# A change to a kernel

A Trainium2 kernel in Tile for eight cores. Each change is traced through the code before it is run; then its result is given, and at the end why.

## The inputs

From the reference program:

~~~python
kernel_name = 'mk_flamingo_gated_d1_seqx_r4_896e5e'
~~~

The reference program's inputs, by name, type and shape, before any split over the cores:

~~~text
x: bfloat16 [32, 256, 256]
ctx_1024: bfloat16 [32, 256, 256]
g_xattn: bfloat16 [1]
g_ffn: bfloat16 [1]
L0_xattn_Wq: bfloat16 [256, 256]
L0_xattn_bq: bfloat16 [256]
L0_xattn_Wk: bfloat16 [256, 256]
L0_xattn_bk: bfloat16 [256]
L0_xattn_Wv: bfloat16 [256, 256]
L0_xattn_bv: bfloat16 [256]
L0_xattn_Wo: bfloat16 [256, 256]
L0_xattn_bo: bfloat16 [256]
L0_ffn_w_gate: bfloat16 [768, 256]
L0_ffn_w_up: bfloat16 [768, 256]
L0_ffn_w_down: bfloat16 [256, 768]
~~~

## The kernel

This version passes the check below. Lines that stand in the diff are not repeated here, as marked.

~~~python
import numpy as np
import ml_dtypes
import concourse.bass as bass
from concourse import mybir
from concourse.kernels.custom_comms.operand import get_peer_info
from concourse.libnrt import PhysicalAddress, logical_to_physical_core_id
F32 = mybir.dt.float32
BF = mybir.dt.bfloat16
I16 = mybir.dt.int16
U16 = mybir.dt.uint16
I8 = mybir.dt.int8
ALU = mybir.AluOpType
ACTF = mybir.ActivationFunctionType
AX = mybir.AxisListType
G8 = [list(range(8))]
W = 178
QMAX = 32767.0
def input_shard_spec():
    c = ("core_a", "core_b", "hbm")
    return {"x": (c, None, None), "ctx_1024": (c, None, None), "L0_ffn_w_gate": (c, None), "L0_ffn_w_up": (c, None), "L0_ffn_w_down": (None, c)}
def _consts():
    bf = ml_dtypes.bfloat16
    p = np.arange(128)
    ident = np.eye(128)
    perm = np.zeros((128, 128))
    perm[p, p ^ 8] = 1.0
    inv = 1.0 / 10000.0 ** (np.arange(0, 16, 2) / 16.0)
    f = np.arange(256)[:, None] * inv[None, :]
    emb = np.concatenate([f, f], -1)
    cos, sin = np.cos(emb).T, np.sin(emb).T
    sin = sin * np.where(np.arange(16) < 8, -1.0, 1.0)[:, None]
    cos, sin = np.tile(cos, (8, 1)), np.tile(sin, (8, 1))
    j = np.arange(W)
    m0 = (np.abs(p[:, None] - j[None]) <= 50)
    m1 = (np.abs(p[:, None] + 50 - j[None]) <= 50)
    mneg = np.where(np.concatenate([m0, m1], 1), 0.0, -240000.0)
# ... lines 37 to 43 stand in the diff
def kernel(tc, ins, outs):
    nc = tc.nc
    V, S, P, T = nc.vector, nc.scalar, nc.gpsimd, nc.tensor
    out = outs[0]
    pid = nc.sync.partition_id()
    big_np, f32_np = _consts()
    cb_d = nc.inline_tensor(big_np, name="cbig")
    cf_d = nc.inline_tensor(f32_np, name="cf32")
    NB = big_np.shape[1]
    with tc.sbuf_pool(name="c", bufs=1) as cp, tc.sbuf_pool(name="w", bufs=3) as wp, tc.psum_pool(name="ps", bufs=1) as pp:
        n = [0]
        def bigps(dt=F32, cols=1024):
            n[0] += 1
            return pp.tile([128, cols], dt, name=f"b{n[0]}", tag="big", bufs=3)
        def sps(shape, dt=F32):
            n[0] += 1
            return pp.tile(shape, dt, name=f"s{n[0]}", tag="g", bufs=2)
        table = [None, None]
        def act(o, i, f, **kw):
            r = S.activation(o, i, f, **kw)
            tc.add_manual_dep(r.ins, table[0].ins.name, mybir.DependencyInfo(mybir.DependencyClass.NoSync, mybir.DependencyReason.DATA), reason="act table")
            table[1] = r
            return r
        def load_table(name):
            r = S.preload_act_table_set(name)
            if table[1] is not None:
                tc.add_manual_dep(r.ins, table[1].ins.name, mybir.DependencyInfo(mybir.DependencyClass.NoSync, mybir.DependencyReason.DATA), reason="act table")
            table[0] = r
        g2 = cp.tile([128, 2], BF, name="g2")
        xt = cp.tile([128, 8, 256], BF, name="xt")
        ct = cp.tile([128, 8, 256], BF, name="ct", tag="L2")
        wn = cp.tile([128, 4, 2, 256], BF, name="wn")
        cb = cp.tile([128, NB], BF, name="cb")
        cf = cp.tile([128, 130], F32, name="cf")
        b6 = cp.tile([6, 128], BF, name="b6")
        bo = cp.tile([128, 256], BF, name="bo")
        wff = cp.tile([128, 704], BF, name="wff")
        def lw(i, k):
            nc.scalar.dma_start(out=wn[:, i], in_=ins["L0_xattn_" + k].rearrange("(c p) f -> p c f", p=128))
        def lx(dst, k, h):
            nc.sync.dma_start(out=dst[:, 4 * h : 4 * h + 4], in_=ins[k][2 * h : 2 * h + 2].rearrange("b (h p) f -> p (b h) f", p=128))
        lx(xt, "x", 0)
        lw(0, "Wk")
        nc.sync.dma_start(out=cb[:, 0:256], in_=cb_d[:, 0:256])
        lw(1, "Wq")
        lx(ct, "ctx_1024", 0)
        for i, k in enumerate(("bk", "bq", "bv")):
            nc.gpsimd.dma_start(out=b6[2 * i : 2 * i + 2, :], in_=ins["L0_xattn_" + k].rearrange("(c p) -> c p", p=128))
        nc.sync.dma_start(out=cb[:, 256:], in_=cb_d[:, 256:])
        lw(2, "Wv")
        nc.sync.dma_start(out=cf[:], in_=cf_d[:, :])
        lx(xt, "x", 1)
        lx(ct, "ctx_1024", 1)
        lw(3, "Wo")
        load_table("natural_log_exp_and_others")
        vp = cp.tile([128, 8, 8, 2, 32], BF, name="vp", tag="L1")
        V.memset(vp[:], 0.0)
        V.memset(wff[96:128, 0:512], 0.0)
        for i, k in enumerate(("g_xattn", "g_ffn")):
            nc.gpsimd.dma_start(out=g2[:, i : i + 1], in_=ins[k][:].partition_broadcast(128))
        nc.gpsimd.dma_start(out=bo[:], in_=ins["L0_xattn_bo"][:].partition_broadcast(128))
        for i, k in enumerate(("w_gate", "w_up")):
            nc.gpsimd.dma_start(out=wff[0:96, i * 256 : i * 256 + 256], in_=ins["L0_ffn_" + k][:, :])
        nc.gpsimd.dma_start(out=wff[:, 512:704].rearrange("p (c f) -> p c f", f=96), in_=ins["L0_ffn_w_down"].rearrange("(c p) f -> p c f", p=128))
        ident, perm = cb[:, 0:128], cb[:, 128:256]
        tab = cb[:, 256:768].rearrange("p (v f) -> p v f", v=2)
        mneg = cb[:, 768 : 768 + 2 * W]
        ones2 = cb[:, 768 + 2 * W : 768 + 2 * W + 64].rearrange("p (a b) -> p a b", a=2)
        mask = cb[:, 832 + 2 * W : 832 + 4 * W]
        identf, me = cf[:, 0:128], cf[:, 128:130]
        onesf = cp.tile([1, 128], F32, name="onesf")
        V.memset(onesf[:], 1.0)
        wT = cp.tile([128, 4, 2, 2, 256], BF, name="wT")
        def wtrans(i, eng):
            nv = 2 if i < 2 else 1
            ps = sps([128, nv * 512], BF)
            for v in range(nv):
                for kc in range(2):
                    for oc in range(2):
                        o = v * 512 + kc * 256 + oc * 128
                        T.transpose(ps[:, o : o + 128], wn[:, i, oc, kc * 128 : kc * 128 + 128], perm if v else ident)
            eng(wT[:, i, 0:nv].rearrange("p v k f -> p (v k f)"), ps[:])
        cT = cp.tile([128, 2, 1024], BF, name="cT", tag="L4")
        xT = cp.tile([128, 2, 1024], BF, name="xT")
        def trans_half(src, dst, h, eng):
            ps = sps([128, 2, 512], BF)
            for kc in range(2):
# ... lines 131 to 137 stand in the diff
            rs = cp.tile([128, nt], F32, name=f"rs{n[0]}")
            for t in range(nt):
# ... lines 140 to 147 stand in the diff
        wtrans(0, S.copy)
        trans_half(ct, cT, 0, S.copy)
        layernorm(xt, xn, 0, 4)
        wtrans(1, V.tensor_copy)
        bps = sps([128, 6], BF)
        T.transpose(bps[:], b6[:], ident[0:6, 0:6])
        bcol = cp.tile([128, 6], BF, name="bcol")
        V.tensor_copy(bcol[:], bps[:])
        bps2 = sps([128, 8])
        T.matmul(bps2[:, 0:4], lhsT=ident, rhs=bcol[:, 0:4], start=True, stop=True)
# ... lines 158 to 166 stand in the diff
            hs = slice(h * 512, h * 512 + 512)
            ps = bigps()
# ... lines 169 to 180 stand in the diff
            d = dst[:, blk, hs]
            last_add[0] = V.tensor_add(d.rearrange("p (a b) -> p a b", a=2), t[:, 0], t[:, 1])
            if i == 0:
                for par in range(2):
                    (P if h else V).tensor_scalar(out=kE[:, par, blk, hs], in0=d, scalar1=me[:, par : par + 1], scalar2=1.0, op0=ALU.mult, op1=ALU.mult)
        def vproj(t0):
            ps = sps([128, 2, 256])
            for t in range(2):
                for kc in range(2):
                    T.matmul(ps[:, t], lhsT=cT[:, kc, (t0 + t) * 128 : (t0 + t) * 128 + 128], rhs=wT[:, 2, 0, kc], start=kc == 0, stop=kc == 1)
            p5 = ps[:].rearrange("p t (a b d) -> p t a b d", b=2, d=16)
            for par in range(2):
# ... lines 193 to 198 stand in the diff
                on_pe = par == 0 or b >= 2
                for rg in range(4 if on_pe else 0):
                    o = (rg % 2) * 512
                    T.matmul(tiles[rg // 2][:, o : o + 2 * W], lhsT=ident, rhs=mneg, start=True, stop=False, skip_group_check=True)
                for kt in range(2):
                    for rg in range(4):
                        o = (rg % 2) * 512 + kt * W
                        T.matmul(
                            tiles[rg // 2][:, o : o + W],
                            lhsT=kE[32 * rg : 32 * rg + 32, par, blk, b * 256 + kt * 128 : b * 256 + kt * 128 + 128],
                            rhs=qT[32 * rg : 32 * rg + 32, blk, b * 256 + kt * 78 : b * 256 + kt * 78 + W],
# ... lines 210 to 219 stand in the diff
            for par in range(2):
                for kt in range(2):
                    for vd in range(2):
                        for rg in range(4):
                            T.matmul(
                                pv[32 * rg : 32 * rg + 32, vd * 256 + kt * 78 : vd * 256 + kt * 78 + W],
                                lhsT=ones2[:, par] if vd else vp[:, b * 2 + kt, blk * 4 + rg, par],
                                rhs=pex[b, blk, par, rg // 2][:, rg % 2, kt * W : kt * W + W],
                                start=(par == 0 and kt == 0 and vd == 0),
                                stop=(par == 1 and kt == 1 and vd == 1),
# ... lines 230 to 239 stand in the diff
        x1 = cp.tile([128, 8, 256], F32, name="x1")
# ... lines 241 to 247 stand in the diff
                for blk in range(2):
# ... lines 249 to 255 stand in the diff
            ps = sps([128, 2, 256], BF)
            for kc in range(2):
                for u in range(2):
                    T.transpose(ps[:, kc, u * 128 : u * 128 + 128], xn2[:, t + u, kc * 128 : kc * 128 + 128], ident)
            S.copy(xnT[:, :, b * 256 : b * 256 + 256], ps[:])
        qk(0, 0, 0, True)
        qk(0, 0, 1, True)
        trans_half(xn, xT, 0, V.tensor_copy)
        qk(1, 0, 0, True)
        wtrans(2, S.copy)
        qk(1, 0, 1, True)
        scores(0, 0)
        vproj(0)
        layernorm(xt, xn, 4, 4)
        trans_half(ct, cT, 1, V.tensor_copy)
        scores(0, 1)
        vproj(2)
        e2 = cp.tile([128, 2], F32, name="e2")
        V.tensor_scalar(out=e2[:], in0=g2[:], scalar1=2.0, scalar2=60.0, op0=ALU.mult, op1=ALU.min)
        act(e2[:], e2[:], ACTF.Exp)
        V.tensor_scalar_add(e2[:], e2[:], 1.0)
        V.reciprocal(e2[:], e2[:])
        V.tensor_scalar(out=th[:], in0=e2[:], scalar1=-2.0, scalar2=1.0, op0=ALU.mult, op1=ALU.add)
        pvs(0, 0)
        trans_half(xn, xT, 1, V.tensor_copy)
        qk(0, 1, 0, True)
        scores(1, 0)
        pvs(0, 1)
        wtrans(3, V.tensor_copy)
        ps = sps([128, 256])
        for kc in range(2):
            T.matmul(ps[:], lhsT=bcol[:, 4 + kc : 5 + kc].to_broadcast([128, 128]), rhs=wT[:, 3, 0, kc], start=kc == 0, stop=kc == 1)
        V.tensor_tensor(out=tbo[:], in0=ps[:], in1=bo[:], op=ALU.add)
        V.tensor_scalar(out=tbo[:], in0=tbo[:], scalar1=th[:, 0:1], scalar2=None, op0=ALU.mult)
        P.tensor_tensor(out=xb[:], in0=xt[:], in1=tbo[:].unsqueeze(1).to_broadcast([128, 8, 256]), op=ALU.add)
        qk(1, 1, 0, True)
        scores(1, 1)
        pvs(1, 0)
        qk(0, 1, 1, True)
        oproj(0)
        vproj(4)
        scores(2, 0)
        pvs(1, 1)
        qk(1, 1, 1, True)
        xtrans(0)
        oproj(1)
        sblk = cp.tile([128, 22], F32, name="sblk")
        sinv = cp.tile([128, 22], F32, name="sinv")
        wq8 = cp.tile([128, 22, 32], I8, name="wq8")
        wdq = cp.tile([128, 704], BF, name="wdq")
        w3 = wff[:].rearrange("p (b k) -> p b k", k=32)
        first = V.tensor_reduce(out=sblk[:], in_=w3, axis=AX.X, op=ALU.max, apply_absolute_value=True)
        V.tensor_scalar(out=sblk[:], in0=sblk[:], scalar1=1.0 / 7.0, scalar2=1e-12, op0=ALU.mult, op1=ALU.max)
        V.reciprocal(sinv[:], sblk[:])
        V.tensor_tensor(out=wq8[:], in0=w3, in1=sinv[:].unsqueeze(2).to_broadcast([128, 22, 32]), op=ALU.mult)
        V.tensor_tensor(out=wdq[:].rearrange("p (b k) -> p b k", k=32), in0=wq8[:], in1=sblk[:].unsqueeze(2).to_broadcast([128, 22, 32]), op=ALU.mult)
        tc.add_manual_dep(first.ins, last_add[0].ins.name, mybir.DependencyInfo(mybir.DependencyClass.NoSync, mybir.DependencyReason.DATA), reason="order")
        vproj(6)
        scores(2, 1)
        pvs(2, 0)
        xtrans(1)
        scores(3, 0)
        pvs(2, 1)
        sgu_w = cp.tile([128, 4, 96], BF, name="sgu_w")
        sd_w = cp.tile([16, 1536], BF, name="sd_w")
        wgu = cp.tile([128, 4, 8, 96], BF, name="wgu")
        wdT = cp.tile([128, 6, 256], BF, name="wdT")
        ps = sps([128, 4, 96], BF)
        for i in range(4):
            T.transpose(ps[:, i], wdq[0:96, i * 128 : i * 128 + 128], ident[0:96, 0:96])
        V.tensor_copy(sgu_w[:], ps[:])
        for hf in range(2):
            ps = sps([16, 768], BF)
            for c in range(3):
                for oc in range(2):
                    o = 512 + oc * 96
                    T.transpose(ps[:, c * 256 + oc * 128 : c * 256 + oc * 128 + 128], wdq[:, o : o + 96].rearrange("p (j c) -> p c j", c=6)[:, 3 * hf + c], ident)
            V.tensor_copy(sd_w[:, hf * 768 : hf * 768 + 768], ps[:])
        wd2 = wdT[:].rearrange("p c f -> p (c f)")
        with tc.collective(replica_groups=G8, shared_outs=[wgu[:], wd2], sems=2) as cc:
            r1, r2 = cc.sems
            i1 = cc.remote_dma_broadcast_einops(wgu[:], sgu_w[:], remote_sem=r1, repeat="R p a f -> S p a R f")
            i2 = cc.remote_dma_broadcast_einops(wd2, sd_w[:], remote_sem=r2, repeat="R j f -> S (R j) f")
            cc.wait_inc(r1, i1, acquire=[wgu[:]])
            cc.wait_inc(r2, i2, acquire=[wd2])
        oproj(2)
        scores(3, 1)
        pvs(3, 0)
        pvs(3, 1)
        oproj(3)
        xtrans(2)
        load_table("exp_and_others")
        xtrans(3)
        def after(x, y):
            tc.add_manual_dep(x.ins, y.ins.name, mybir.DependencyInfo(mybir.DependencyClass.NoSync, mybir.DependencyReason.DATA), reason="order")
        def gsend(loc, k):
            nm = f"gm{n[0]}"
            n[0] += 1
            ev = cp.tile([128, 8, k], F32, name=nm + "e")
            lm = cp.tile([128, k], F32, name=nm + "l")
            with tc.collective(replica_groups=G8, shared_outs=[ev[:]], sems=1) as cc:
                (recv,) = cc.sems
                inc = cc.remote_dma_broadcast_einops(ev[:], loc[:], remote_sem=recv, repeat="R p f -> S p R f")
                cc.wait_inc(recv, inc, acquire=[ev[:]])
# ... lines 360 to 365 stand in the diff
            for i in range(k):
                T.transpose(ps[:, i], lm[:, i : i + 1], identf)
            V.tensor_reduce(out=row[:], in_=ps[:], axis=AX.X, op=ALU.max)
# ... lines 369 to 403 stand in the diff
                for h in range(2):
                    T.matmul(ps[:, h * 512 : h * 512 + 512], lhsT=wgu[:, i * 2 + kc].rearrange("p r f -> p (r f)").rearrange("p (m c) -> p c m", c=6)[:, c], rhs=xq[:, kc, h * 512 : h * 512 + 512], start=kc == 0, stop=kc == 1)
            S.copy(gb[:, i, c], ps[:])
# ... lines 407 to 479 stand in the diff
        g_u = gsend(redmax(stm[1][:], "l4"), 1)
        for c in range(3, 6):
# ... lines 482 to 505 stand in the diff
                act(uq[:, c], gb[:, 1, c], ACTF.Identity, scale=cu[:])
            else:
                P.tensor_scalar(out=uq[:, c], in0=gb[:, 1, c], scalar1=cu[:], scalar2=1.0, op0=ALU.mult, op1=ALU.mult)
        def product(c):
            V.tensor_tensor(out=pb[:, c], in0=hq[:, c], in1=uq[:, c], op=ALU.mult)
# ... lines 511 to 523 stand in the diff
        for c in range(3):
            uquant(c)
        for c in range(3):
            hquant(c + 3)
            product(c)
            uquant(c + 3)
        for c in range(3, 6):
# ... lines 531 to 537 stand in the diff
        V.tensor_tensor(out=co[:], in0=fp[:], in1=iso[:], op=ALU.mult)
        V.tensor_tensor(out=to[:], in0=so[:], in1=th[:, 1:2], op=ALU.mult)
        oi = hb[:].bitcast(I16)
        oq = cp.tile([128, 6, 1024], BF, name="oq", tag="L1")
        res = cp.tile([128, 8, 256], BF, name="res", tag="L3")
        every = cp.tile([128, 4, 8, 2, 256], BF, name="every", tag="L5")
        for t in range(4):
            hs = slice(t * 256, t * 256 + 256)
            for c in (0, 3):
                V.tensor_scalar(out=oi[:, c : c + 3, hs], in0=pb[:, c : c + 3, hs], scalar1=co[:], scalar2=None, op0=ALU.mult)
            S.copy(oq[:, 0:3, hs], oi[:, 0:3, hs])
            V.tensor_copy(oq[:, 3:6, hs], oi[:, 3:6, hs])
            for u in range(2):
                ps = sps([128, 256])
                for i, c in enumerate((3, 4, 5, 0, 1, 2)):
                    T.matmul(ps[:], lhsT=oq[:, c, (2 * t + u) * 128 : (2 * t + u) * 128 + 128], rhs=wdT[:, c], start=i == 0, stop=i == 5)
                V.scalar_tensor_tensor(out=res[:, 2 * t + u], in0=ps[:], scalar=to[:], in1=x1[:, 2 * t + u], op0=ALU.mult, op1=ALU.add)
        with tc.collective(replica_groups=G8, shared_outs=[every[:]], sems=4) as cc:
            for arm in tc.SwitchCoreId([mybir.EngineType.Pool], n=256):
                rank = arm.logical % 8
                phys = [PhysicalAddress.from_phys(logical_to_physical_core_id(arm.logical - rank + r, arm.node_id_4), node_id=arm.node_id_4) for r in range(8)]
                if rank:
                    info = get_peer_info(phys[rank], phys[0])
                    for t in range(4):
                        cc.remote_dma(every[:, t, rank], res[:, 2 * t : 2 * t + 2], remote_sem=cc.sems[t], pid=info.peer_pid, routing_id=info.peer_routing_id, dma_engine_mask=info.peer_dma_mask)
                else:
                    cc.wait_entry_barrier(synchronizes=[every[:]])
                    total = sum(get_peer_info(phys[r], phys[0]).peer_dma_mask.bit_count() for r in range(1, 8))
                    for t in range(4):
                        cc.wait_inc(cc.sems[t], total, acquire=[every[:, t]])
        with tc.If(pid == 0):
            for t in range(4):
                nc.sync.dma_start(out=out[t].rearrange("(h p) f -> p h f", p=128), in_=res[:, 2 * t : 2 * t + 2])
                for h in range(2):
                    nc.sync.dma_start(out=out[:, :, :].rearrange("(r t) (h p) f -> t h p r f", t=4, p=128)[t, h, :, 1:8], in_=every[:, t, 1:8, h])
~~~

## The check

Each version is built for the chip and then run in the instruction-level simulator with its race detector on. The run must end, and the outputs must be finite and agree with the reference within bounds. A version can fail by a data race, a semaphore race, a deadlock, NaN or inf, wrong values, a read of memory that it has not written, or a refusal by the build. The simulator fills memory that was never written with NaN and refuses most reads of bytes that still belong to an earlier tile. Tile gives a tile its slot at its first write; tiles of one tag take their slots in the order in which the code first writes them, while other ready work may be reordered; a deadlock over slots is found when the kernel is built. The race detector takes semaphore waits and drains, with what follows from them, as order. Queue order serves between TensorE's matmuls and transposes, except in the row-tile case below; on another engine it does not order a compute instruction's write after an earlier compute instruction's read, whatever the distance. It also counts as data races, when nothing orders them, two engines on one PSUM bank and 32-partition quadrant, reads included; two matmuls from different row tiles of one tiling mode into one bank and quadrant; and two Pool instructions in which different Q7 cores both read or both write the same 16 partitions, the cores being counted from each operand's start partition. A wait on an engine's compute instruction covers its earlier compute instructions. Most reads of SBUF or PSUM bytes last written under another tensor's name are refused, padding included.

## Change 1, to the kernel above

~~~diff
--- before.py
+++ after.py
@@ -37,7 +37,7 @@
     ones = np.zeros((128, 2, 32))
     ones[:, 0, :16] = 1
     ones[:, 1, 16:] = 1
-    big = np.concatenate([ident, perm, cos, sin, mneg, ones.reshape(128, 64), m0, m1], 1).astype(bf)
+    big = np.concatenate([ident, perm, cos, sin, mneg, ones.reshape(128, 64), m0 * 3.3e38, m1 * 3.3e38], 1).astype(bf)
     me = ((p // 16) % 2 == 0)
     f32 = np.concatenate([ident, np.stack([me, ~me], 1)], 1).astype(np.float32)
     return np.ascontiguousarray(big), np.ascontiguousarray(f32)
@@ -131,7 +131,9 @@
                 for t in range(4):
                     T.transpose(ps[:, kc, t * 128 : t * 128 + 128], src[:, 4 * h + t, kc * 128 : kc * 128 + 128], ident)
             eng(dst[:, :, h * 512 : h * 512 + 512], ps[:])
-        def layernorm(src, dst, t0, nt):
+        half = cp.tile([128, 2], F32, name="half")
+        V.memset(half[:], -0.5)
+        def layernorm(src, dst, t0, nt, slow=False):
             n[0] += 1
             st = cp.tile([128, nt, 6], F32, name=f"st{n[0]}")
             mv = cp.tile([128, nt, 2], F32, name=f"mv{n[0]}")
@@ -140,8 +142,11 @@
                 V.bn_stats(st[:, t], src[:, t0 + t])
                 V.bn_aggr(mv[:, t], st[:, t])
             V.tensor_scalar_add(rs[:], mv[:, :, 1], 1e-5)
-            act(rs[:], rs[:], ACTF.Ln)
-            act(rs[:], rs[:], ACTF.Exp, scale=-0.5)
+            if slow:
+                P.tensor_tensor(out=rs[:], in0=rs[:], in1=half[:, 0:nt], op=ALU.pow)
+            else:
+                act(rs[:], rs[:], ACTF.Ln)
+                act(rs[:], rs[:], ACTF.Exp, scale=-0.5)
             for t in range(nt):
                 V.tensor_scalar(out=dst[:, t0 + t], in0=src[:, t0 + t], scalar1=mv[:, t, 0:1], scalar2=rs[:, t : t + 1], op0=ALU.subtract, op1=ALU.mult)
         xn = cp.tile([128, 8, 256], BF, name="xn", tag="L3")
@@ -158,9 +163,9 @@
         T.matmul(bps2[:, 4:8], lhsT=perm, rhs=bcol[:, 0:4], start=True, stop=True)
         bias = cp.tile([128, 2, 4], F32, name="bias")
         V.tensor_copy(bias[:].rearrange("p a b -> p (a b)"), bps2[:])
-        kqT = cp.tile([128, 2, 2, 1024], BF, name="kqT", tag="L7")
+        kqT = cp.tile([128, 2, 2, 1024], BF, name="kqT")
         kT, qT = kqT[:, 0], kqT[:, 1]
-        kE = cp.tile([128, 2, 2, 1024], BF, name="kE", tag="L6")
+        kE = cp.tile([128, 2, 2, 1024], BF, name="kE")
         last_add = [None]
         def qk(i, h, blk, on_act):
             src, dst = ((cT, kT), (xT, qT))[i]
@@ -169,12 +174,13 @@
             for v in range(2):
                 for kc in range(2):
                     T.matmul(ps[:, v * 512 : v * 512 + 512], lhsT=wT[:, i, v, kc, blk * 128 : blk * 128 + 128], rhs=src[:, kc, hs], start=kc == 0, stop=kc == 1)
-            t = wp.tile([128, 2, 2, 256], BF, name="t", bufs=3)
+            n[0] += 1
+            tk = wp.tile([128, 2, 2, 2, 256], BF, name=f"tk{n[0]}", tag="A", bufs=3)
+            t, kb = tk[:, 0], tk[:, 1]
             if on_act:
-                kb = wp.tile([128, 2, 2, 256], BF, name="kb", bufs=3)
                 for v in range(2):
                     act(kb[:, v], ps[:, v * 512 : v * 512 + 512].rearrange("p (a b) -> p a b", a=2), ACTF.Identity, bias=bias[:, v, i * 2 + blk : i * 2 + blk + 1])
-                V.tensor_tensor(out=t[:], in0=kb[:], in1=tab.unsqueeze(2).to_broadcast([128, 2, 2, 256]), op=ALU.mult)
+                V.tensor_tensor(out=t, in0=kb, in1=tab.unsqueeze(2).to_broadcast([128, 2, 2, 256]), op=ALU.mult)
             else:
                 for v in range(2):
                     V.scalar_tensor_tensor(out=t[:, v], in0=ps[:, v * 512 : v * 512 + 512].rearrange("p (a b) -> p a b", a=2), scalar=bias[:, v, i * 2 + blk : i * 2 + blk + 1], in1=tab[:, v].unsqueeze(1).to_broadcast([128, 2, 256]), op0=ALU.add, op1=ALU.mult)
@@ -193,6 +199,7 @@
                 V.tensor_copy(vp[:, t0 : t0 + 2, :, par, par * 16 : par * 16 + 16], p5[:, :, :, par])
         oT = cp.tile([128, 2, 1024], BF, name="oT")
         pex = {}
+        gd = cp.tile([128, 8], F32, name="gd")
         def scores(b, blk):
             for par in range(2):
                 tiles = [bigps(), bigps()]
@@ -210,10 +217,11 @@
                             start=not on_pe, stop=kt == 1 or not on_pe, skip_group_check=True,
                         )
                 for rp in range(2):
-                    e = wp.tile([128, 2, 2 * W], BF, name="e", bufs=10)
-                    act(e[:], tiles[rp][:].rearrange("p (a b) -> p a b", a=2)[:, :, 0 : 2 * W], ACTF.Exp, scale=0.25)
+                    n[0] += 1
+                    e = wp.tile([128, 1024], BF, name=f"e{n[0]}", tag="E", bufs=10)[:, 0 : 4 * W].rearrange("p (a b) -> p a b", a=2)
+                    act(e, tiles[rp][:].rearrange("p (a b) -> p a b", a=2)[:, :, 0 : 2 * W], ACTF.Exp, scale=0.25)
                     if not on_pe:
-                        V.tensor_tensor(out=e[:], in0=e[:], in1=mask.unsqueeze(1).to_broadcast([128, 2, 2 * W]), op=ALU.mult)
+                        V.tensor_tensor(out=e, in0=e, in1=mask.unsqueeze(1).to_broadcast([128, 2, 2 * W]), op=ALU.min)
                     pex[b, blk, par, rp] = e
         def pvs(b, blk):
             pv = sps([128, 512])
@@ -230,10 +238,12 @@
                                 skip_group_check=True,
                                 tile_position=(0, 32 * rg),
                             )
-            ln = wp.tile([128, 256], F32, name="ln")
+            ln = wp.tile([128, 256], F32, name="ln", bufs=2)
+            ri = wp.tile([128, 256], F32, name="ri", bufs=2)
             act(ln[:], pv[:, 256:512], ACTF.Ln)
-            act(ln[:], ln[:], ACTF.Exp, scale=-1.0)
-            V.tensor_tensor(out=oT[:, blk, b * 256 : b * 256 + 256], in0=pv[:, 0:256], in1=ln[:], op=ALU.mult)
+            act(ri[:], ln[:], ACTF.Exp, scale=-1.0)
+            V.tensor_tensor(out=oT[:, blk, b * 256 : b * 256 + 256], in0=pv[:, 0:256], in1=ri[:], op=ALU.mult)
+            V.tensor_reduce(out=gd[:, 2 * b + blk : 2 * b + blk + 1], in_=ln[:], axis=AX.X, op=ALU.max, apply_absolute_value=True)
         xb = cp.tile([128, 8, 256], F32, name="xb")
         tbo = cp.tile([128, 256], F32, name="tbo")
         th = cp.tile([128, 2], F32, name="th")
@@ -241,7 +251,7 @@
         xn2 = cp.tile([128, 8, 256], BF, name="xn2")
         xnT = cp.tile([128, 2, 1024], BF, name="xnT")
         st1 = cp.tile([128, 4], F32, name="st1")
-        def oproj(b):
+        def oproj(b, slow=False):
             t = 2 * b
             ps = sps([128, 2, 256])
             for u in range(2):
@@ -249,7 +259,46 @@
                     T.matmul(ps[:, u], lhsT=oT[:, blk, (t + u) * 128 : (t + u) * 128 + 128], rhs=wT[:, 3, 0, blk], start=blk == 0, stop=blk == 1)
             for u in range(2):
                 V.scalar_tensor_tensor(out=x1[:, t + u], in0=ps[:, u], scalar=th[:, 0:1], in1=xb[:, t + u], op0=ALU.mult, op1=ALU.add)
-            layernorm(x1, xn2, t, 2)
+            layernorm(x1, xn2, t, 2, slow)
+        def slow_attention(b):
+            for blk in range(2):
+                for qt in range(2):
+                    pv = sps([128, 128])
+                    for rg in range(4):
+                        for par in range(2):
+                            r = slice(32 * rg, 32 * rg + 32)
+                            ps = sps([128, W])
+                            k0 = b * 256 + 78 * qt
+                            q0 = b * 256 + 128 * qt
+                            T.matmul(ps[:], lhsT=qT[r, blk, q0 : q0 + 128], rhs=kE[r, par, blk, k0 : k0 + W], start=True, stop=True)
+                            n[0] += 1
+                            sf = wp.tile([128, 1024], F32, name=f"a{n[0]}", tag="A", bufs=3)
+                            ew = wp.tile([128, 1024], BF, name=f"e{n[0]}", tag="E", bufs=10)
+                            s = sf[:, 0:W]
+                            mx, sm = sf[:, 200:201], sf[:, 201:202]
+                            V.scalar_tensor_tensor(out=s, in0=mneg[:, qt * W : qt * W + W], scalar=1e25, in1=ps[:], op0=ALU.mult, op1=ALU.add)
+                            V.tensor_reduce(out=mx, in_=s, axis=AX.X, op=ALU.max)
+                            V.tensor_scalar(out=s, in0=s, scalar1=mx, scalar2=None, op0=ALU.subtract)
+                            S.activation(s, s, ACTF.Exp, scale=0.25)
+                            V.tensor_reduce(out=sm, in_=s, axis=AX.X, op=ALU.add)
+                            V.reciprocal(sm, sm)
+                            V.memset(ew[:, 0:256], 0.0)
+                            V.tensor_scalar(out=ew[:, 78 * qt : 78 * qt + W], in0=s, scalar1=sm, scalar2=None, op0=ALU.mult)
+                            pt = bigps(BF, 2048)
+                            for kt in range(2):
+                                T.transpose(pt[:, kt * 128 : kt * 128 + 128], ew[:, kt * 128 : kt * 128 + 128], ident)
+                            V.tensor_copy(ew[:, 256:512], pt[:, 0:256])
+                            for kt in range(2):
+                                T.matmul(
+                                    pv[r, :],
+                                    lhsT=vp[:, b * 2 + kt, blk * 4 + rg, par],
+                                    rhs=ew[:, 256 + kt * 128 : 384 + kt * 128],
+                                    start=(par == 0 and kt == 0),
+                                    stop=(par == 1 and kt == 1),
+                                    skip_group_check=True,
+                                    tile_position=(0, 32 * rg),
+                                )
+                    V.tensor_copy(oT[:, blk, b * 256 + qt * 128 : b * 256 + qt * 128 + 128], pv[:])
         def xtrans(b):
             t = 2 * b
             V.tensor_reduce(out=st1[:, b : b + 1], in_=xn2[:, t : t + 2].rearrange("p a b -> p (a b)"), axis=AX.X, op=ALU.max, apply_absolute_value=True)
@@ -360,6 +409,7 @@
             return nm, ev, lm, k
         def gfinish(g):
             nm, ev, lm, k = g
+            n[0] += 1
             V.tensor_reduce(out=lm[:], in_=ev[:].rearrange("p r k -> p k r"), axis=AX.X, op=ALU.max)
             row = cp.tile([1, k], F32, name=nm + "r")
             ps = sps([1, k, 128])
@@ -369,35 +419,53 @@
             ps2 = sps([128, k])
             T.matmul(ps2[:], lhsT=onesf[:], rhs=row[:], start=True, stop=True)
             return ps2
-        def gmax(loc, k):
-            return gfinish(gsend(loc, k))
-        sc = lambda nm: cp.tile([128, 1], F32, name=nm)
+        tiny = {}
+        def sc(nm, dt=F32, k=1):
+            if nm not in tiny:
+                tiny[nm] = cp.tile([128, k], dt, name=nm)
+            return tiny[nm]
         def ts(o, i, s1, s2, op0, op1):
-            V.tensor_scalar(out=o[:], in0=i, scalar1=s1, scalar2=s2, op0=op0, op1=op1)
-        def absmax(src, acc, nm="ab"):
-            ab = wp.tile([128, 1024], BF, name=nm, bufs=2 if nm == "ab" else 1)
+            return V.tensor_scalar(out=o[:], in0=i, scalar1=s1, scalar2=s2, op0=op0, op1=op1)
+        def scratch(dt=BF):
+            n[0] += 1
+            return wp.tile([128, 1024], dt, name=f"e{n[0]}", tag="E", bufs=10)
+        def rowmax(src, acc, op=ALU.max):
+            ab = scratch()
+            return V.tensor_scalar(out=ab[:], in0=src, scalar1=1.0, scalar2=None, op0=ALU.mult, op1=op, accum_out=acc)
+        def absmax(src, acc):
+            ab = scratch()
             first = V.tensor_scalar(out=ab[:].bitcast(U16), in0=src.bitcast(U16), scalar1=0x7FFF, scalar2=None, op0=ALU.bitwise_and)
             return first, V.tensor_scalar(out=ab[:], in0=ab[:], scalar1=1.0, scalar2=None, op0=ALU.mult, op1=ALU.max, accum_out=acc)
         def redmax(st, nm):
             l = sc(nm)
             V.tensor_reduce(out=l[:], in_=st, axis=AX.X, op=ALU.max)
             return l
-        gx = gfinish(gsend(redmax(st1[:], "l1"), 1))
-        sx, isx = sc("sx"), sc("isx")
-        ts(sx, gx[:], 1.0 / QMAX, 1e-12, ALU.mult, ALU.max)
-        V.reciprocal(isx[:], sx[:])
         xi = cp.tile([128, 2, 1024], I16, name="xi", tag="L2")
         xq = cp.tile([128, 2, 1024], BF, name="xq", tag="L4")
-        for h in range(2):
-            hs = slice(h * 512, h * 512 + 512)
-            r = V.tensor_scalar(out=xi[:, :, hs], in0=xnT[:, :, hs], scalar1=isx[:], scalar2=None, op0=ALU.mult)
-            if h:
-                after(r, prev)
-            prev = V.tensor_copy(xq[:, :, hs], xi[:, :, hs])
+        lx1 = sc("lx1", k=2)
+        gxs = sc("gxs", k=2)
+        def quant_x():
+            V.tensor_reduce(out=lx1[:, 0:1], in_=st1[:], axis=AX.X, op=ALU.max)
+            gx = gfinish(gsend(lx1, 2))
+            sx, isx = sc("sx"), sc("isx")
+            ts(sx, gx[:, 0:1], 1.0 / QMAX, 1e-12, ALU.mult, ALU.max)
+            V.reciprocal(isx[:], sx[:])
+            V.tensor_copy(gxs[:], gx[:])
+            prev = None
+            for h in range(2):
+                hs = slice(h * 512, h * 512 + 512)
+                r = V.tensor_scalar(out=xi[:, :, hs], in0=xnT[:, :, hs], scalar1=isx[:], scalar2=None, op0=ALU.mult)
+                if prev is not None:
+                    after(r, prev)
+                prev = V.tensor_copy(xq[:, :, hs], xi[:, :, hs])
         gb = cp.tile([128, 2, 6, 1024], BF, name="gb", tag="L5")
         gq = gb[:, 0].bitcast(I16)
         uq = gb[:, 1].bitcast(I16)
         stm = [cp.tile([128, 6], F32, name=f"stm{i}") for i in range(4)]
+        sqa = cp.tile([128, 4, 1024], U16, name="sqa", tag="L7")
+        hb = cp.tile([128, 6, 1024], BF, name="hb", tag="L6")
+        pb = hb
+        hq = hb[:].bitcast(I16)
         def project(i, c):
             ps = bigps()
             for kc in range(2):
@@ -407,73 +475,71 @@
         ucl = [None]
         def scales(g, nm):
             s, inv, c = sc(nm + "s"), sc(nm + "i"), sc(nm + "c")
-            ts(s, g[:], sx[:], 1.0 / QMAX, ALU.mult, ALU.mult)
+            ts(s, g[:], sc("sx")[:], 1.0 / QMAX, ALU.mult, ALU.mult)
             ts(s, s[:], 1e-12, None, ALU.max, ALU.bypass)
             V.reciprocal(inv[:], s[:])
-            ucl[0] = V.tensor_scalar(out=c[:], in0=inv[:], scalar1=sx[:], scalar2=None, op0=ALU.mult)
+            ucl[0] = ts(c, inv[:], sc("sx")[:], None, ALU.mult, ALU.bypass)
             return s, c
-        st2 = cp.tile([128, 2], F32, name="st2")
-        def signed(src, acc, op):
-            ab = wp.tile([128, 1024], BF, name="ab", bufs=2)
-            V.tensor_scalar(out=ab[:], in0=src, scalar1=1.0, scalar2=None, op0=ALU.mult, op1=op, accum_out=acc)
-        def ha_scale(g, c_src):
+        def ha_scale(g):
+            sh, ish, ch, fh = sc("sh"), sc("ish"), sc("ch"), sc("fh")
             ts(sh, g[:], fh[:], 1.0 / QMAX, ALU.mult, ALU.mult)
             ts(sh, sh[:], 1e-12, None, ALU.max, ALU.bypass)
             V.reciprocal(ish[:], sh[:])
             V.tensor_tensor(out=ch[:], in0=fh[:], in1=ish[:], op=ALU.mult)
-        for c in range(6):
-            project(0, c)
-            signed(gb[:, 0, c], stm[0][:, c : c + 1], ALU.max)
-            signed(gb[:, 0, c], stm[2][:, c : c + 1], ALU.min)
-        V.tensor_reduce(out=st2[:, 0:1], in_=stm[0][:], axis=AX.X, op=ALU.max)
-        V.tensor_reduce(out=st2[:, 1:2], in_=stm[2][:], axis=AX.X, op=ALU.min)
-        ts(st2[:, 1:2], st2[:, 1:2], -1.0, None, ALU.mult, ALU.bypass)
-        g_g = gsend(st2, 2)
+        def gate_phase():
+            for c in range(6):
+                project(0, c)
+                rowmax(gb[:, 0, c], stm[0][:, c : c + 1])
+                rowmax(gb[:, 0, c], stm[2][:, c : c + 1], ALU.min)
+            st2 = sc("st2", k=2)
+            V.tensor_reduce(out=st2[:, 0:1], in_=stm[0][:], axis=AX.X, op=ALU.max)
+            V.tensor_reduce(out=st2[:, 1:2], in_=stm[2][:], axis=AX.X, op=ALU.min)
+            V.tensor_scalar(out=st2[:, 1:2], in0=st2[:, 1:2], scalar1=-1.0, scalar2=None, op0=ALU.mult)
+            return gsend(st2, 2)
+        def gate_scales(g_g):
+            gg = gfinish(g_g)
+            gm2, gmx = sc("gm2", k=2), sc("gmx")
+            V.tensor_copy(gm2[:], gg[:])
+            V.tensor_tensor(out=gmx[:], in0=gm2[:, 0:1], in1=gm2[:, 1:2], op=ALU.max)
+            sg, cg = scales(gmx, "g")
+            ts(sc("hsg"), sg[:], 0.5, None, ALU.mult, ALU.bypass)
+            ts(sc("fh"), sg[:], 1.0 / 65536.0, None, ALU.mult, ALU.bypass)
+        def sigmoid_q(c, hold=None):
+            tt = wp.tile([128, 1024], F32, name=f"a{n[0]}", tag="A", bufs=3)
+            n[0] += 1
+            act(tt[:], gq[:, c], ACTF.Tanh, scale=sc("hsg")[:])
+            sq = scratch(U16)[:] if hold is None else hold
+            P.tensor_scalar(out=sq, in0=tt[:], scalar1=32768.0, scalar2=32768.0, op0=ALU.mult, op1=ALU.add)
+            return sq
+        def gquant(c):
+            return V.tensor_scalar(out=gq[:, c], in0=gb[:, 0, c], scalar1=sc("gc")[:], scalar2=None, op0=ALU.mult)
+        V.tensor_reduce(out=lx1[:, 1:2], in_=gd[:], axis=AX.X, op=ALU.max)
+        quant_x()
+        g_g = gate_phase()
         for c in range(6):
             project(1, c)
             if c < 3:
                 absmax(gb[:, 1, c], stm[1][:, c : c + 1])
-        gg = gfinish(g_g)
-        gm2, gmx = cp.tile([128, 2], F32, name="gm2"), sc("gmx")
-        V.tensor_copy(gm2[:], gg[:])
-        V.tensor_tensor(out=gmx[:], in0=gm2[:, 0:1], in1=gm2[:, 1:2], op=ALU.max)
-        sg, cg = scales(gmx, "g")
-        hsg, fh = sc("hsg"), sc("fh")
-        ts(hsg, sg[:], 0.5, None, ALU.mult, ALU.bypass)
-        ts(fh, sg[:], 1.0 / 65536.0, None, ALU.mult, ALU.bypass)
-        qp, tp, sp_, hp, df = cp.tile([128, 1], I16, name="qp"), sc("tp"), cp.tile([128, 1], U16, name="sp_"), sc("hp"), sc("df")
-        sqa = cp.tile([128, 4, 1024], U16, name="sqa", tag="L7")
-        def sigmoid_q(c, fallback=False):
-            tt = wp.tile([128, 1024], F32, name="ttf" if fallback else "tt", bufs=1 if fallback else 2)
-            act(tt[:], gq[:, c], ACTF.Tanh, scale=hsg[:])
-            if fallback:
-                sq = wp.tile([128, 1024], U16, name="sqf", bufs=1)[:]
-            elif c < 4:
-                sq = sqa[:, c]
-            else:
-                sq = wp.tile([128, 1024], U16, name="sq", bufs=2)[:]
-            P.tensor_scalar(out=sq, in0=tt[:], scalar1=32768.0, scalar2=32768.0, op0=ALU.mult, op1=ALU.add)
-            return sq
-        def gquant(c):
-            return V.tensor_scalar(out=gq[:, c], in0=gb[:, 0, c], scalar1=cg[:], scalar2=None, op0=ALU.mult)
+        gate_scales(g_g)
+        qp, tp, sp_, hp, df, dd = sc("qp", I16), sc("tp"), sc("sp_", U16), sc("hp"), sc("df"), sc("dd")
         gq0 = gquant(0)
-        ts(qp, gm2[:, 0:1], cg[:], None, ALU.mult, ALU.bypass)
-        act(tp[:], qp[:], ACTF.Tanh, scale=hsg[:])
-        pre = {0: sigmoid_q(0)}
+        ts(qp, sc("gm2", k=2)[:, 0:1], sc("gc")[:], None, ALU.mult, ALU.bypass)
+        act(tp[:], qp[:], ACTF.Tanh, scale=sc("hsg")[:])
+        pre = {0: sigmoid_q(0, sqa[:, 0])}
         gquant(1)
         ts(sp_, tp[:], 32768.0, 32768.0, ALU.mult, ALU.add)
         V.tensor_tensor(out=hp[:], in0=qp[:], in1=sp_[:], op=ALU.mult)
-        sh, ish, ch = sc("sh"), sc("ish"), sc("ch")
-        ts(df, sg[:], 0.25, 0.279, ALU.mult, ALU.add)
+        ts(df, sc("gs")[:], 0.25, 0.279, ALU.mult, ALU.add)
+        ts(dd, hp[:], sc("fh")[:], df[:], ALU.mult, ALU.subtract)
+        ts(dd, dd[:], 0.0, None, ALU.is_lt, ALU.bypass)
         flag = cp.tile([1, 1], mybir.dt.int32, name="flag")
-        dd = sc("dd")
-        ts(dd, hp[:], fh[:], df[:], ALU.mult, ALU.subtract)
-        V.tensor_scalar(out=flag[:], in0=dd[0:1, :], scalar1=0.0, scalar2=None, op0=ALU.is_lt)
-        ha_scale(hp, None)
-        hb = cp.tile([128, 6, 1024], BF, name="hb", tag="L6")
+        fs = sc("fs")
+        ts(fs, gxs[:, 1:2], 55.0, 2.0, ALU.is_gt, ALU.mult)
+        V.tensor_tensor(out=flag[:], in0=dd[0:1, :], in1=fs[0:1, :], op=ALU.add)
+        ha_scale(hp)
         gquant(2)
         for c in range(1, 3):
-            pre[c] = sigmoid_q(c)
+            pre[c] = sigmoid_q(c, sqa[:, c])
         for c in range(3, 6):
             first, last = absmax(gb[:, 1, c], stm[1][:, c : c + 1])
             after(first, gq0)
@@ -482,24 +548,34 @@
             after(gquant(c), last)
         for c in range(2):
             after(V.tensor_tensor(out=hb[:, c], in0=gq[:, c], in1=pre[c], op=ALU.mult), last)
-        pre[3] = sigmoid_q(3)
-        fv = nc.values_load(flag[0:1, 0:1], min_val=0, max_val=1)
+        pre[3] = sigmoid_q(3, sqa[:, 3])
+        fv = nc.values_load(flag[0:1, 0:1], min_val=0, max_val=3)
         with tc.If(fv > 0):
+            with tc.If(fv > 1):
+                for b in range(4):
+                    slow_attention(b)
+                    oproj(b, True)
+                    xtrans(b)
+                quant_x()
+                gate_scales(gate_phase())
+                for c in range(6):
+                    project(1, c)
+                    absmax(gb[:, 1, c], stm[1][:, c : c + 1])
+                    gquant(c)
+                g_u2 = gsend(redmax(stm[1][:], "l4"), 1)
+                V.tensor_copy(g_u[1][:], g_u2[1][:])
             for c in range(6):
-                sq = sigmoid_q(c, True)
+                sq = sigmoid_q(c, sqa[:, c] if c < 4 else None)
                 V.tensor_tensor(out=hb[:, c], in0=gq[:, c], in1=sq, op=ALU.mult)
-                absmax(hb[:, c], stm[2][:, c : c + 1], "abf")
-            ghf = gmax(redmax(stm[2][:], "l3"), 1)
-            ha_scale(ghf, None)
-        pb = hb
-        hq = hb[:].bitcast(I16)
+                absmax(hb[:, c], stm[2][:, c : c + 1])
+            ha_scale(gfinish(gsend(redmax(stm[2][:], "l3"), 1)))
         def hquant(c):
+            if c < 2:
+                V.tensor_scalar(out=hq[:, c], in0=hb[:, c], scalar1=sc("ch")[:], scalar2=None, op0=ALU.mult)
+                return
             sq = pre[c] if c in pre else sigmoid_q(c)
-            if c < 2:
-                V.tensor_scalar(out=hq[:, c], in0=hb[:, c], scalar1=ch[:], scalar2=None, op0=ALU.mult)
-                return
-            gc = wp.tile([128, 1024], BF, name="gc", bufs=2)
-            act(gc[:], gq[:, c], ACTF.Identity, scale=ch[:])
+            gc = scratch()
+            act(gc[:], gq[:, c], ACTF.Identity, scale=sc("ch")[:])
             after(V.tensor_tensor(out=hq[:, c], in0=gc[:], in1=sq, op=ALU.mult), ucl[0])
         def uquant(c):
             if c in (1, 4):
@@ -511,13 +587,12 @@
             if c in (0, 5):
                 absmax(pb[:, c], stm[3][:, c : c + 1])
             else:
-                ab = wp.tile([128, 1024], BF, name="ab", bufs=2)
+                ab = scratch()
                 act(ab[:], pb[:, c], ACTF.Abs)
-                V.tensor_scalar(out=ab[:], in0=ab[:], scalar1=1.0, scalar2=None, op0=ALU.mult, op1=ALU.max, accum_out=stm[3][:, c : c + 1])
+                rowmax(ab[:], stm[3][:, c : c + 1])
         for c in range(2):
             hquant(c)
-        gu = gfinish(g_u)
-        su, cu = scales(gu, "u")
+        su, cu = scales(gfinish(g_u), "u")
         for c in range(4, 6):
             pre[c] = sigmoid_q(c)
         hquant(2)
@@ -531,7 +606,7 @@
             product(c)
         gp = gfinish(gsend(redmax(stm[3][:], "l5"), 1))
         fp, so, iso, co, to = sc("fp"), sc("so"), sc("iso"), sc("co"), sc("to")
-        V.tensor_tensor(out=fp[:], in0=sh[:], in1=su[:], op=ALU.mult)
+        V.tensor_tensor(out=fp[:], in0=sc("sh")[:], in1=su[:], op=ALU.mult)
         ts(so, gp[:], fp[:], 1.0 / QMAX, ALU.mult, ALU.mult)
         ts(so, so[:], 1e-12, None, ALU.max, ALU.bypass)
         V.reciprocal(iso[:], so[:])
~~~

### Trace

1. The hunks, in order.
- `_consts`: the multiplicative mask becomes `m0 * 3.3e38, m1 * 3.3e38`, in the same columns of `cb`.
- `layernorm`: a new tile `half` [128,2] and a `slow` arm with a Pool `pow`.
- `kqT`, `kE`: tags L7 and L6 dropped, so each has its own slot.
- `qk`: `t` and `kb` become halves of one `tk`, tag A, 3 bufs.
- `scores`: `e` is a slice of a 1024-wide tile, tag E, 10 bufs; the mask op is `min`.
- `pvs`: `ln` and a new `ri`, 2 bufs each; a new `gd` column.
- `oproj(slow)` and a new `slow_attention`, using PSUM tags g and big.
- `gfinish` bumps `n`; `sc` caches tiles; `scratch`, `rowmax` and `absmax` use tag E.
- `quant_x`, `gate_phase` and `gate_scales` wrap old code; `lx1` and `gxs` have two columns.
- `flag` takes values 0 to 3; a nested `tc.If(fv > 1)` holds three more collectives.
- `hquant` and `product` use `scratch`; `g_u` is consumed by `scales(gfinish(g_u), "u")`.

2. Mask. 3.3e38 is below the bf16 maximum of about 3.39e38, so the cast stays finite. In range, `min(e, 3.3e38)` is `e`; out of range, `min(e, 0)` is 0 since an exponential is not negative. This equals the old product for finite `e`, and also bounds inf. `mask` is read only under `not on_pe`. Closed.

3. Tag A. `tk` is 2·2·2·256 bf16 = 4096 B; the float32 users `[128, 1024]` are also 4096 B. `t = tk[:, 0]` is [128,2,2,256], so `t[:, v]` and `t[:, 0]` keep their shapes. With `on_act` false the `kb` half is unwritten and unread. With it true, two `act` calls fill `kb[:, 0]` and `kb[:, 1]` before the multiply. Closed.

4. Tag E. `[:, 0 : 4 * W]` is 712 elements, rearranged to [128,2,356]. The reader `pex[...][:, rg % 2, kt * W : kt * W + W]` reaches column 355. Each `scores` holds four tiles; the order of `scores` and `pvs` leaves at most eight alive, below 10. Later, `pre[4]` and `pre[5]` hold two slots and each `gc` or `ab` is freed after its own last use, so eight remain for short uses. No cycle.

5. SBUF space. Added: `kqT` and `kE` outside shared tags, 8192 B each; `e` from 10·1440 (1424 padded to a multiple of 32) to 10·2048, +6080; `ln`/`ri` 4·1024 against 3·1024, +1024. Total 23488. Removed: `ab` 4096, `abf` 2048, `tt` 8192, `ttf` 4096, `sq` 4096, `sqf` 2048, `gc` 4096 = 28672. `t` plus `kb` equals `tk`. The change saves about 5 KB before a few small columns. Space does not refuse it.

6. `pvs`. `ri` is written from `ln`, then multiplied into `pv[:, 0:256]`. The V read of the `pv` bank follows S's read of it through `ln` and `ri`, so one bank is not read by two engines at once. The reduce reads `ln` and nothing rewrites it. For b, blk = 0,0 / 1,1 / 3,1 the column is 0 / 3 / 7; all eight calls precede the reduce into `lx1[:, 1:2]`, so `gd` is fully written.

7. `quant_x` on the first trip. `lx1[:, 1:2]` is written just before, `lx1[:, 0:1]` inside. `gsend(lx1, 2)` makes `ev` [128,8,2]; `gfinish` transposes i = 0, 1 into a [1,2,128] PSUM tile and returns [128,2]. `sx` takes column 0; `gxs` copies both. All cores see one maximum, so `fs` agrees everywhere. The first `h` skips `after`; the second is ordered after the first copy.

8. Is the flag legal and right? `dd` becomes 0 or 1 through `is_lt`; `fs` is `(x > 55) * 2`; their float32 sum into int32 is 0 to 3, matching `max_val=3`. Both inputs start at partition 0, so no quadrant question arises. `dd` derives from globally reduced scales, so cores branch alike and collectives inside the branches meet their peers.

9. Cached names. `sc("sx")`, `sc("gc")`, `sc("hsg")`, `sc("fh")` and `sc("gs")` are first written by `quant_x` and `gate_scales` before any use. `sh`, `ish`, `ch` are written by `ha_scale(hp)` before the branch, so the not-taken path has them. `hp` is the U16/I16 product, as before. `gm2` is requested with `k=2` both times.

10. `slow_attention`, PSUM slots. Tag g has two slots. First writes run `ps`(rg0, par0), `pv`, `ps`(rg0, par1), and so on. `ps` is freed by its `scalar_tensor_tensor`; `pv` keeps the other slot. With slots taken from the free pool, each next `ps` gets the freed one. At the next `qt` the `ps` comes first and `pv` follows once the copy to `oT` frees the old one. `pt` is 2048 bf16 = 4096 B, the size of tag big. PSUM stays 6 + 2 banks.

11. Row tiles. Matmuls on row tiles rg 0 and rg 1 may write the same `ps` bank, but V's read and slot release stand between them. The `pv` matmuls use all 128 rows and quadrant `r`; `start` is set once per quadrant, and per the Trainium skill's PSUM page that clears only that bank × quadrant.

12. Indices. qt=1: keys from b·256+78, mask `|p+50-j|`, weights to `ew[:, 78:256]`; with memset 0:256 first, all transposed columns are written. Only one PSUM input enters the V op. -240000·1e25 is about -2.4e30, finite. `mx` is a float32 pointer scalar in the same tile, ordered by Tile.

13. Operand of `S.activation(s, s, ACTF.Exp)` without the table edge: the branch is scheduled as a unit, after `load_table("exp_and_others")`, on which its `act` calls depend, and that set has exp and tanh. The slow layernorm avoids `Ln`, which is outside the named set use. Pool `pow` touches only SBUF float32 `rs` and `half[:, 0:2]`; the Trainium skill does not say whether `pow` is accepted in that Pool instruction. This remains a build risk.

14. Reused collective sources. In the nested branch `lx1`, `st2` and `l4` are rewritten after earlier broadcasts read them. Tile records accesses, and the branch runs only when |ln denominator| exceeds 55, which ordinary float32 draws would not reach: exp of quarter-scaled scores over at most 101 keys gives logs of a few units. `V.tensor_copy(g_u[1][:], ...)` writes `ev` only after its `wait_inc` acquire, under its own name.

15. Lifetimes into the branch. `vp` (L1) precedes `oq`; `kqT` and `kE` now outlive `sqa` and `hb`, which is why their tags were dropped; `xi`, `xq`, `gb` are still live before `every`. Fallback `sqa[:, c]` is rewritten for c < 4 and read by `hquant` for c = 2, 3; c = 4, 5 are recomputed after.

16. Names. `n` at the first `qk` is past 6, so bigps names do not meet `b6`; `e2` and `st1` do not meet the counted names either. `ucl[0]` is set by the final `scales` before `hquant(2)`, outside the branch.

17. Weighing. The executed path computes the same values with less space. The riskiest new access is the slow branch's rewriting of `kE`-era state and PSUM `pv` held across eight `ps` tiles, closed by the untagged `kE`/`kqT` and the free slot of tag g. Remaining doubt is the build of the nested collectives and Pool `pow`. The forecast is that the version passes.

Verdict before the run: it passes the check (chance of passing: 73 in 100).

### Result

The version passed the check.

## Why change 1 passed

A near version deadlocked:

~~~text
concourse.bass_interp.DeadlockException: Deadlock detected!
Tile sqa_1150 (needed by I-1326, InstTensorScalarPtr from kernel.py::512) is waiting for a slot of tag 'L7' of pool 'c' (bufs=1); all of that tag's slots are held by kqT_203.
Tile a162_1373 (needed by I-1374, InstActivation from kernel.py::63) is waiting for a slot of tag 'A' of pool 'w' (bufs=3); all of that tag's slots are held by a155_1324, a156_1345, a157_1348.
If the tiles on a line above must be live at the same time, raise bufs= for their tag or give some of them another tag.
[cut]
~~~

From that version to this one:

~~~diff
--- before.py
+++ after.py
@@ -164,5 +164,5 @@
         bias = cp.tile([128, 2, 4], F32, name="bias")
         V.tensor_copy(bias[:].rearrange("p a b -> p (a b)"), bps2[:])
-        kqT = cp.tile([128, 2, 2, 1024], BF, name="kqT", tag="L7")
+        kqT = cp.tile([128, 2, 2, 1024], BF, name="kqT")
         kT, qT = kqT[:, 0], kqT[:, 1]
         kE = cp.tile([128, 2, 2, 1024], BF, name="kE")
~~~

The easiest place to break was the lifetime of `kqT` and `kE`. The new `slow_attention` reads `qT[r, blk, q0 : q0 + 128]` and `kE[r, par, blk, k0 : k0 + W]` inside `tc.If(fv > 0)`. Before that branch the code already writes `sqa`, tag L7, through `pre = {0: sigmoid_q(0, sqa[:, 0])}`, and `hb`, tag L6.

In the near version `kqT` still had `tag="L7"` in a pool with `bufs=1`. Its last reader stood in the later branch, so its slot could not be released, while `sqa` needed that slot first. The message names this pair: `sqa_1150` waits for a slot of L7, held by `kqT_203`. The line with `name="kqT"` and no tag gives it a slot of its own; `kE` without `L6` does the same against `hb`.

The second line of the message, three tag A tiles holding all slots, likely follows from the first. The Pool instruction that reads each Tanh tile writes `sqa`; with it blocked, those `a` tiles are never released. Tag A still has `bufs=3` in the passing version.

The rule, from the message: a tile waits while all slots of its tag are held by tiles still in use. The space is paid for by the removed `tt`, `sq`, `ab` and `gc` tiles.

On a chip. No chip run of this version is shown, and a pass in the simulator leaves that open.

The trace in hindsight. Step 15 decided it: `kqT` and `kE` "now outlive" `sqa` and `hb`, "which is why their tags were dropped".

False in step 15: the word "outlive". `hquant(2)` and `hquant(3)` still read `sqa`, and the output code still reads `hb`, after the branch that holds the last readers of `kqT` and `kE`. What forces the separate slots is that `kqT` and `kE` are still live when `sqa` and `hb` are first written.

Step 5's sum stands: 23488 B added, 28672 B removed, 5184 B saved before a few small columns, with L7 kept at 8192 B for `sqa` and L6 at 12288 B for `hb`.

Step 17 calls the slow rewriting "of `kE`-era state"; `slow_attention` only reads `kE`.

The build settles step 13's doubt over Pool `pow`. That the slow branch stays untaken was a guess; nothing shown says whether the run took it.

To carry over. When a new late or conditional branch rereads an early tile, check whether that tile's tag is needed by another tile first written before the branch; with one slot, if the two must be live at the same time, the early tile must have a slot of its own.
